# A change to a kernel

A Trainium2 kernel in raw Bass. Each change is traced through the code before it is run; then its result is given, and at the end why.

## The inputs

From the reference program:

~~~python
kernel_name = 'mk_rec_standalone_d1_rec_r8_2362e5'
_drawn_inputs = setup_inputs
def setup_inputs(seed: int=0):
    np.random.seed(seed)
    _w = jnp.asarray
    def _rec_inputs():
        import jax
        import jax.numpy as jnp
        _rk = jax.random.key(seed)
        r_x = 8.71811e-05 + 1.00005 * jax.random.normal(jax.random.fold_in(_rk, 1), (512, 39, 16), jnp.float32)
        return r_x
    r_x = _rec_inputs()
    def _L0_rec_setup():
        import jax, jax.numpy as jnp
        import numpy as np
        B, F, D = (1024, 39, 16)
        HIDDEN = [128, 128, 128]
        def _cin(x, Ws, bs):
            F0 = x.shape[1]
            h = x
            outs = []
            n = len(Ws)
            for i, (W, b) in enumerate(zip(Ws, bs)):
                L = W.shape[-1]
                Fk = h.shape[1]
                Wr = W.reshape(F0, Fk, L)
                z = jnp.einsum('bfd,bgd->bfgd', x, h)
                cur = jax.nn.relu(jnp.einsum('bfgd,fgl->bld', z, Wr) + b[None, :, None])
                if i != n - 1:
                    h = cur[:, :L // 2]
                    direct = cur[:, L // 2:]
                else:
                    direct = cur
                outs.append(direct)
            return jnp.concatenate(outs, axis=1).sum(-1)
        key = jax.random.key(seed)
        ks = jax.random.split(key, 8)
        x = jax.random.normal(ks[0], (B, F, D), dtype=jnp.float32)
        field_nums = [F]
        Ws, bs = ([], [])
        for i, L in enumerate(HIDDEN):
            fan_in = field_nums[0] * field_nums[-1]
            lim = np.sqrt(6.0 / fan_in)
            Ws.append(jax.random.uniform(ks[1 + i], (fan_in, L), jnp.float32, -lim, lim))
            bs.append(jnp.zeros((L,), jnp.float32))
            field_nums.append(L // 2)
        return {'x': x, 'W0': Ws[0], 'W1': Ws[1], 'W2': Ws[2], 'b0': bs[0], 'b1': bs[1], 'b2': bs[2]}
    _L0_rec_all = _L0_rec_setup()
    _L0_rec_in = {k: v for k, v in _L0_rec_all.items() if k in ('W0', 'W1', 'W2', 'b0', 'b1', 'b2')}
    del _L0_rec_all
    return {'r_x': r_x, 'L0_rec_W0': _L0_rec_in['W0'], 'L0_rec_W1': _L0_rec_in['W1'], 'L0_rec_W2': _L0_rec_in['W2'], 'L0_rec_b0': _L0_rec_in['b0'], 'L0_rec_b1': _L0_rec_in['b1'], 'L0_rec_b2': _L0_rec_in['b2']}
def setup_inputs(seed=0):
    import zlib
    import numpy as np
    out = dict(_drawn_inputs(seed))
    spreads = {'L0_rec_b0': (0.0, 0.1), 'L0_rec_b1': (0.0, 0.1), 'L0_rec_b2': (0.0, 0.1)}
    factors = {}
    for name, (base, spread) in spreads.items():
        noise = np.random.default_rng([zlib.crc32(name.encode()), seed]).standard_normal(out[name].shape)
        drawn = base * np.exp(spread * noise) if base else spread * noise
        out[name] = jnp.asarray(drawn.astype(out[name].dtype))
    for name, factor in factors.items():
        out[name] = (out[name] * factor).astype(out[name].dtype)
    return out
~~~

## The kernel

This version passes the check below.

~~~python
from contextlib import ExitStack
import concourse.bass as bass
from concourse import mybir
F32 = mybir.dt.float32
F32R = mybir.dt.float32r
ALU = mybir.AluOpType
ACT = mybir.ActivationFunctionType
P = 128
B = 512
D = 16
F = 39
L = 128
H = L // 2
GROUP = 2
XLOAD = 2
SHIFTS = F // 2 + 1
TILES = {0: 7, 1: 20, 2: 20}
RING = 8
LAG = {0: 5, 1: 7, 2: 7}
PAIR_ROWS = 3 * F
VV, PP, PN, N = (2, 0, 0), (0, 2, 0), (0, 1, 1), (0, 0, 1)
PS = PP
MIX = {0: [VV, PN, PP, N],
       1: [VV, PN, PP, PN, VV, PN, PP, PN, PN, PS],
       2: [PP, PN, VV, PN, PP, PN, VV, PN, PN, PS]}
HALF = F // 2
TAIL = 6
ORDER = [*range(8), 9, 8]
STEPS = ([(1, g, 0) for g in ORDER] + [(2, g, -1) for g in ORDER[TAIL:]]
         + [(0, g, 1) for g in range(4)] + [(2, g, 0) for g in ORDER[:TAIL]])
STEP = {(layer, g): s for s, (layer, g, _) in enumerate(STEPS)}
A_LAST, B_LAST, C_LAST = STEP[1, ORDER[-1]], STEP[2, ORDER[-1]], STEP[0, 3]
STEADY = 1
assert len(STEPS) % RING == 0
def steps_of(i):
    if not isinstance(i, int):
        return list(range(len(STEPS)))
    return [s for s, (_, _, off) in enumerate(STEPS) if 0 <= i + off < D]
def tally(counts):
    total, at = 0, {}
    for i in range(-1, D + 1):
        for s in steps_of(i):
            total += counts(*MIX[STEPS[s][0]][STEPS[s][1]])
            at[i, s] = total
    each = sum(counts(*MIX[layer][g]) for layer, g, _ in STEPS)
    def after(i, s):
        if isinstance(i, int):
            return at[i, s]
        return (i - STEADY) * each + at[STEADY, s]
    return after
groups_over = tally(lambda v, p, n: 1)
vect_over = tally(lambda v, p, n: int(v > 0))
pool_over = tally(lambda v, p, n: int(p > 0))
rounded_over = tally(lambda v, p, n: int(v + p > 0))
def slot_of(i, s):
    return (groups_over(i if isinstance(i, int) else STEADY, s) - 1) % RING
def zh_at(slot):
    return slot // 2 * 3 + slot % 2 * 2
def tiles_of(layer, g):
    return min(GROUP, TILES[layer] - GROUP * g)
SPLIT, NATIVE = {}, {}
for _layer in (0, 1, 2):
    for _t in range(TILES[_layer]):
        _v, _p, _n = MIX[_layer][_t // GROUP]
        assert _v + _p + _n == tiles_of(_layer, _t // GROUP)
        assert _v + _p - (_layer > 0 and _t // GROUP == HALF // GROUP) <= 2 - STEP[_layer, _t // GROUP] % 2
        _to = SPLIT if _t % GROUP < _v + _p else NATIVE
        _to[_layer, _t] = len(_to)
W2_STAGED = [6, 7, 8, 9, STEP[0, 0]]
W2_ROUNDED = [8, 9, STEP[0, 0], STEP[0, 1], STEP[0, 2]]
ODD_NATIVE = {layer: [t for ly, t in NATIVE if ly == layer and t % 4 != 3] for layer in MIX}
W_LOADS = {layer: 4 + len(ODD_NATIVE[layer]) for layer in MIX}
SPLIT_GROUPS = {layer: sum(v + p > 0 for v, p, _ in MIX[layer]) for layer in MIX}
def cin_kernel(nc, x, x_halves, w0a, w0b, w1, w2, b, ident_dram, out):
    with ExitStack() as ctx:
        def sb(name, shape, dt):
            return ctx.enter_context(nc.sbuf_tensor(name, shape, dt))
        def pb(name, shape):
            return ctx.enter_context(nc.psum_tensor(name, shape, F32))
        def sem(name):
            return ctx.enter_context(nc.semaphore(name))
        xb = [sb(f"xb{k}", [P, TILES[1], B], F32) for k in range(2)]
        xr = sb("xr", [P, TILES[0], B], F32)
        x3 = sb("x3", [P, B], F32)
        with nc.sbuf_tensor("z", [P, RING, GROUP, B], F32) as z:
            pass
        zl = sb("zl", [P, RING, GROUP, B], F32R)
        zh = sb("zh", [P, RING // 2 * 3, B], F32R)
        zh_half = {n: sb(f"zh_half{n}", [P, B], F32R) for n in (1, 2)}
        wh = sb("wh", [P, len(SPLIT), L], F32R)
        wl = sb("wl", [P, len(SPLIT), L], F32R)
        wn = sb("wn", [P, len(NATIVE), L], F32)
        direct01 = sb("direct01", [P, B], F32)
        direct2 = sb("direct2", [P, B], F32)
        sum01 = sb("sum01", [P, B], F32)
        sum2 = sb("sum2", [P, B], F32)
        bias = sb("bias", [P, 3], F32)
        ident = sb("ident", [P, P], F32)
        acc = {n: pb(f"acc{n}", [P, B]) for n in (0, 1, 2)}
        h = {1: pb("h_in1", [P, B]), 2: pb("h_in2", [P, B]), 0: pb("x3p", [P, B])}
        zv = pb("zv", [P, 2, B])
        stage = xb[1][:].rearrange("p t (a l) -> p (t a) l", l=L)
        stage_at = {0: 2 * TILES[0], 1: 3 * TILES[0], 2: B // L * (2 * TAIL)}
        assert stage_at[1] + TILES[1] <= stage_at[2] <= B // L * TILES[1] - TILES[2]
        x_in = [[sem(f"x_in{k}_{g}") for g in range(5)] for k in range(2)]
        xr_in = [sem(f"xr_in{g}") for g in range(2)]
        x3_in = sem("x3_in")
        x3_ready = sem("x3_ready")
        w0_in, w_in = sem("w0_in"), {1: sem("w1_in"), 2: sem("w2_in")}
        bias_in, ident_in = sem("bias_in"), sem("ident_in")
        w0_folded, w0_native = sem("w0_folded"), sem("w0_native")
        w_rounded, w_split = sem("w_rounded"), {n: sem(f"w{n}_split") for n in (0, 1, 2)}
        z_made = sem("z_made")
        zh_ready = sem("zh_ready")
        vect_split, pool_split = sem("vect_split"), sem("pool_split")
        group_used = sem("group_used")
        h_ready = {1: sem("h1_ready"), 2: sem("h2_ready")}
        acc_read = {n: sem(f"acc{n}_read") for n in (0, 1, 2)}
        sums_zero = sem("sums_zero")
        before_half = {n: sem(f"before_half{n}") for n in (1, 2)}
        added01, added2 = sem("added01"), sem("added2")
        turned, out_ready, out_done = sem("turned"), sem("out_ready"), sem("out_done")
        def rows(layer):
            return PAIR_ROWS if layer == 0 else P
        block = ctx.enter_context(nc.Block())
        @block.sync
        def _(sp):
            wide = XLOAD * GROUP
            x_loads = TILES[1] // wide
            def load_x(chunk, par, q):
                for half in range(2):
                    src = x_halves[chunk, half, wide * q, :]
                    src = bass.AP(tensor=src.tensor, offset=src.offset, ap=[[0, H], [1, wide * B]])
                    sp.dma_start(xb[par][half * H:(half + 1) * H, wide * q:wide * (q + 1), :].rearrange("p t n -> p (t n)"),
                                 src).then_inc(x_in[par][q], 16)
            def load_shifted(chunk, q):
                t0, n = wide * q, min(wide, TILES[0] - wide * q)
                for j in range(3):
                    src = x[chunk, 3 * t0 + j, :]
                    src = bass.AP(tensor=src.tensor, offset=src.offset, ap=[[B, F], [3 * B, n], [1, B]])
                    sp.dma_start(xr[j * F:(j + 1) * F, t0:t0 + n, :], src).then_inc(xr_in[q], 16)
            def load_x3(chunk):
                for j in range(3):
                    sp.dma_start(x3[j * F:(j + 1) * F, :], x[chunk, 0:F, :]).then_inc(x3_in, 16)
            def iteration(i, par):
                first, last = (i == 0, i == D - 2) if isinstance(i, int) else (False, False)
                if not last:
                    sp.wait_ge(x3_ready, i + 2)
                    load_x3(i + 2)
                for q in range(x_loads):
                    g = max(XLOAD * q, XLOAD * q + 1, key=ORDER.index)
                    if first:
                        split = 1 if g < TAIL else 2
                        sp.wait_ge(w_split[split], SPLIT_GROUPS[split])
                    elif g < TAIL:
                        sp.wait_ge(z_made, groups_over(i - 1, STEP[2, g]))
                    else:
                        sp.wait_ge(z_made, groups_over(i, STEP[2, g]))
                    load_x(i + 1, 1 - par, q)
                if not last:
                    for q in range(2):
                        sp.wait_ge(z_made, groups_over(i, STEP[0, XLOAD * q + 1]))
                        load_shifted(i + 2, q)
            def load_weights(layer, w):
                whole = TILES[layer] - 1
                sp.dma_start(stage[:, stage_at[layer]:stage_at[layer] + whole, :],
                             w[0:whole * P, :].rearrange("(t p) l -> p t l", p=P)).then_inc(w_in[layer], 16)
                for half in range(2):
                    sp.dma_start(stage[half * H:(half + 1) * H, stage_at[layer] + HALF, :],
                                 w[whole * P:F * H, :]).then_inc(w_in[layer], 16)
                at, n = NATIVE[layer, 3], whole // 4
                assert [NATIVE[layer, 4 * k + 3] for k in range(n)] == list(range(at, at + n))
                src = w[3 * P:4 * P, :]
                src = bass.AP(tensor=src.tensor, offset=src.offset, ap=[[L, P], [4 * P * L, n], [1, L]])
                sp.dma_start(wn[:, at:at + n, :], src).then_inc(w_in[layer], 16)
                for t in ODD_NATIVE[layer]:
                    sp.dma_start(wn[:, NATIVE[layer, t], :], w[t * P:(t + 1) * P, :]).then_inc(w_in[layer], 16)
            load_x3(0)
            for q in range(2):
                load_shifted(0, q)
            load_weights(1, w1)
            sp.dma_start(bias[:], b).then_inc(bias_in, 16)
            for q in range(2):
                load_x(0, 0, q)
            sp.wait_ge(x3_ready, 1)
            load_x3(1)
            load_x(0, 0, 2)
            load_weights(2, w2)
            for q in range(3, x_loads):
                load_x(0, 0, q)
            for q in range(2):
                sp.wait_ge(z_made, groups_over(-1, STEP[0, XLOAD * q + 1]))
                load_shifted(1, q)
            sp.dma_start(ident[:], ident_dram).then_inc(ident_in, 16)
            iteration(0, 0)
            with sp.Fori(0, (D - 4) // 2) as pair:
                iteration(2 * pair + 1, 1)
                iteration(2 * pair + 2, 0)
            iteration(D - 3, 1)
            iteration(D - 2, 0)
            sp.wait_ge(out_ready, 2)
            sp.dma_start(out.rearrange("(k p) c -> p k c", p=P),
                         z[:, 0, 0:2, :].rearrange("p a (k c) -> p (a k) c", c=2 * L)).then_inc(out_done, 16)
            sp.wait_ge(out_done, 16)
        @block.vector
        def _(dve):
            def split_weights(layer, groups):
                for g in groups:
                    v, p, _ = MIX[layer][g]
                    if v + p:
                        at = SPLIT[layer, GROUP * g]
                        s0 = stage_at[layer] + GROUP * g
                        dve.tensor_tensor(wl[:, at:at + v + p, :], stage[:, s0:s0 + v + p, :],
                                          wh[:, at:at + v + p, :].bitcast(F32), ALU.subtract).then_inc(w_split[layer], 1)
            def make(i, s, par):
                layer, g, off = STEPS[s]
                v, _, _ = MIX[layer][g]
                rw, n, slot = rows(layer), tiles_of(layer, g), slot_of(i, s)
                over = groups_over(i, s)
                if layer == 0:
                    dve.wait_ge(xr_in[g // XLOAD], 48 * (i + 2))
                    if g == 0:
                        dve.wait_ge(x3_ready, i + 2)
                else:
                    nth = (i + off) // 2 if isinstance(i, int) else (i + off - (par + off) % 2) // 2
                    dve.wait_ge(x_in[(par + off) % 2][g // XLOAD], 32 * (nth + 1))
                    if g == 0:
                        dve.wait_ge(h_ready[layer], 2 * (i + 1))
                if v:
                    if not (isinstance(i, int) and vect_over(i, s) == 1):
                        dve.wait_ge(vect_split, vect_over(i, s) - 1)
                    to = zv[0:rw, 0:n, :]
                else:
                    if not (isinstance(i, int) and over <= RING):
                        dve.wait_ge(group_used, over - RING)
                    to = z[0:rw, slot, 0:n, :]
                t0 = GROUP * g
                xs = xr if layer == 0 else xb[(par + off) % 2]
                dve.tensor_tensor(to, xs[0:rw, t0:t0 + n, :], h[layer][0:rw, :].unsqueeze(1).to_broadcast([rw, n, B]),
                                  ALU.mult).then_inc(z_made, 1)
            def split(i, s):
                rw, slot = rows(STEPS[s][0]), slot_of(i, s)
                dve.wait_ge(zh_ready, rounded_over(i, s))
                dve.tensor_tensor(zl[0:rw, slot, :, :], zv[0:rw, :, :],
                                  zh[0:rw, zh_at(slot):zh_at(slot) + 2, :].bitcast(F32),
                                  ALU.subtract).then_inc(vect_split, 1)
            def iteration(i, par):
                waiting = None
                for s in steps_of(i):
                    if isinstance(i, int) and i == 0 and s in W2_ROUNDED:
                        two = W2_ROUNDED.index(s)
                        dve.wait_ge(w_rounded, SPLIT_GROUPS[0] + SPLIT_GROUPS[1] + 2 * two + 2)
                        split_weights(2, (2 * two, 2 * two + 1))
                    make(i, s, par)
                    if waiting is not None:
                        split(i, waiting)
                    layer, g, _ = STEPS[s]
                    waiting = s if MIX[layer][g][0] else None
                assert waiting is None
            dve.memset(sum01[:], 0.0).then_inc(sums_zero, 1)
            dve.memset(sum2[:], 0.0).then_inc(sums_zero, 1)
            dve.wait_ge(w0_in, 32)
            folded = stage_at[0]
            dve.tensor_tensor(stage[:, folded:folded + TILES[0], :], stage[:, 0:TILES[0], :],
                              stage[:, TILES[0]:2 * TILES[0], :], ALU.add).then_inc(w0_folded, 1)
            dve.wait_ge(w0_folded, 1)
            for (layer, t), at in NATIVE.items():
                if layer == 0:
                    dve.tensor_copy(wn[:, at, :], stage[:, folded + t, :]).then_inc(w0_native, 1)
            dve.wait_ge(w_rounded, SPLIT_GROUPS[0])
            split_weights(0, range(4))
            iteration(-1, 1)
            dve.wait_ge(w_rounded, SPLIT_GROUPS[0] + SPLIT_GROUPS[1])
            split_weights(1, range(10))
            iteration(0, 0)
            with dve.Fori(0, (D - 4) // 2) as pair:
                iteration(2 * pair + 1, 1)
                iteration(2 * pair + 2, 0)
            iteration(D - 3, 1)
            iteration(D - 2, 0)
            iteration(D - 1, 1)
            iteration(D, 0)
            dve.wait_ge(turned, 1)
            dve.tensor_copy(z[:, 0, 0:2, :].rearrange("p a (k c) -> p (a k) c", c=2 * L)[:, :, 0:L],
                            acc[1][:].rearrange("p (k c) -> p k c", c=L)).then_inc(out_ready, 1)
        @block.scalar
        def _(act):
            def round_weights(layer, groups):
                for g in groups:
                    v, p, _ = MIX[layer][g]
                    if v + p:
                        at = SPLIT[layer, GROUP * g]
                        s0 = stage_at[layer] + GROUP * g
                        act.activation(wh[:, at:at + v + p, :], stage[:, s0:s0 + v + p, :], ACT.Copy).then_inc(w_rounded, 1)
            def round_products(i, s):
                layer, g, _ = STEPS[s]
                v, p, _ = MIX[layer][g]
                rw, slot, k = rows(layer), slot_of(i, s), v + p
                if k == 0:
                    return
                if not (isinstance(i, int) and groups_over(i, s) <= RING):
                    act.wait_ge(group_used, groups_over(i, s) - RING)
                act.wait_ge(z_made, groups_over(i, s))
                if layer and g == HALF // GROUP:
                    act.activation(zh[:, zh_at(slot), :], z[:, slot, 0, :], ACT.Copy)
                    act.activation(zh_half[layer][H:P, :], z[H:P, slot, 1, :], ACT.Copy)
                    act.activation(zl[0:H, slot, 1, :], z[0:H, slot, 1, :], ACT.Copy).then_inc(zh_ready, 1)
                    return
                src = zv[0:rw, 0:k, :] if v else z[0:rw, slot, 0:k, :]
                act.activation(zh[0:rw, zh_at(slot):zh_at(slot) + k, :], src, ACT.Copy).then_inc(zh_ready, 1)
            def relu_out(layer, i, h_free, group, direct):
                act.wait_ge(group_used, group)
                if layer == 1 and not (isinstance(i, int) and i < 1):
                    act.wait_ge(added01, i)
                if h_free is not None:
                    act.wait_ge(z_made, h_free)
                for half in range(2):
                    act.activation(h[layer + 1][half * H:(half + 1) * H, :], acc[layer][0:H, :], ACT.Relu,
                                   bias=bias[0:H, layer:layer + 1]).then_inc(h_ready[layer + 1], 1)
                act.activation(direct, acc[layer][H:L, :], ACT.Relu,
                               bias=bias[H:L, layer:layer + 1]).then_inc(acc_read[layer], 1)
            def relu_last(i):
                act.wait_ge(group_used, groups_over(i, B_LAST))
                if not (isinstance(i, int) and i < 2):
                    act.wait_ge(added2, i - 1)
                act.activation(direct2[:], acc[2][:], ACT.Relu, bias=bias[:, 2:3]).then_inc(acc_read[2], 1)
            def copy_x3(i, g_done):
                act.wait_ge(x3_in, 48 * (i + 3))
                if g_done is not None:
                    act.wait_ge(z_made, g_done)
                act.activation(h[0][0:PAIR_ROWS, :], x3[0:PAIR_ROWS, :], ACT.Copy).then_inc(x3_ready, 1)
            def iteration(i, par):
                number = isinstance(i, int)
                for s in steps_of(i):
                    if number and i == 0 and s in W2_STAGED:
                        act.wait_ge(w_in[2], 16 * W_LOADS[2])
                        two = W2_STAGED.index(s)
                        round_weights(2, (2 * two, 2 * two + 1))
                    if s == A_LAST + LAG[1] or (number and i == D - 1 and s == STEP[2, 0]):
                        relu_out(1, i, None if number and i < 1 else groups_over(i, B_LAST),
                                 groups_over(i, A_LAST), direct01[H:L, :])
                    if s == B_LAST + LAG[2] and not (number and i < 1):
                        relu_last(i)
                    if s == C_LAST + LAG[0] and not (number and i > D - 2):
                        relu_out(0, i, groups_over(i, A_LAST), groups_over(i, C_LAST), direct01[0:H, :])
                    round_products(i, s)
                    if s == C_LAST and not (number and i >= D - 2):
                        copy_x3(i, groups_over(i, C_LAST))
            act.dma_start(stage[:, 0:TILES[0], :], w0a).then_inc(w0_in, 16)
            act.dma_start(stage[:, TILES[0]:2 * TILES[0], :], w0b).then_inc(w0_in, 16)
            act.wait_ge(x3_in, 48)
            act.activation(h[0][0:PAIR_ROWS, :], x3[0:PAIR_ROWS, :], ACT.Copy).then_inc(x3_ready, 1)
            act.wait_ge(w0_folded, 1)
            round_weights(0, range(4))
            for s in steps_of(-1):
                round_products(-1, s)
            act.wait_ge(w_in[1], 16 * W_LOADS[1])
            round_weights(1, range(10))
            act.wait_ge(bias_in, 16)
            act.wait_ge(sums_zero, 2)
            relu_out(0, -1, None, groups_over(-1, C_LAST), sum01[0:H, :])
            copy_x3(-1, groups_over(-1, C_LAST))
            iteration(0, 0)
            with act.Fori(0, (D - 4) // 2) as pair:
                iteration(2 * pair + 1, 1)
                iteration(2 * pair + 2, 0)
            iteration(D - 3, 1)
            iteration(D - 2, 0)
            iteration(D - 1, 1)
            iteration(D, 0)
            relu_last(D)
            act.wait_ge(turned, 2)
            act.activation(z[:, 0, 0:2, :].rearrange("p a (k c) -> p (a k) c", c=2 * L)[:, :, L:2 * L],
                           acc[2][:].rearrange("p (k c) -> p k c", c=L), ACT.Copy).then_inc(out_ready, 1)
        @block.gpsimd
        def _(pool):
            def split_products(i, s):
                layer, g, _ = STEPS[s]
                _, p, _ = MIX[layer][g]
                rw, slot = rows(layer), slot_of(i, s)
                if p == 0:
                    return
                pool.wait_ge(zh_ready, rounded_over(i, s))
                if layer and g == HALF // GROUP:
                    pool.tensor_tensor(zl[:, slot, 0, :], z[:, slot, 0, :], zh[:, zh_at(slot), :].bitcast(F32),
                                       ALU.subtract).then_inc(before_half[layer], 1)
                    pool.wait_ge(before_half[layer], i + 2 - layer)
                    pool.tensor_tensor(zl[H:P, slot, 1, :], z[H:P, slot, 1, :], zh_half[layer][H:P, :].bitcast(F32),
                                       ALU.subtract).then_inc(pool_split, 1)
                    pool.wait_ge(pool_split, pool_over(i, s))
                    return
                hi = zh[0:rw, zh_at(slot):zh_at(slot) + p, :]
                pool.tensor_tensor(zl[0:rw, slot, 0:p, :], z[0:rw, slot, 0:p, :], hi.bitcast(F32),
                                   ALU.subtract).then_inc(pool_split, 1)
            def add_last(i):
                pool.wait_ge(acc_read[2], i)
                if not (isinstance(i, int) and i < 2):
                    pool.wait_ge(added2, i - 1)
                pool.tensor_tensor(sum2[:], sum2[:], direct2[:], ALU.add).then_inc(added2, 1)
            def add_first(i):
                number = isinstance(i, int)
                lo = 0
                pool.wait_ge(acc_read[1], i + 1)
                if number and i == D - 1:
                    lo = H
                    pool.wait_ge(pool_split, pool_over(D, STEP[2, TAIL]))
                else:
                    pool.wait_ge(acc_read[0], i + 2)
                if not (number and i < 1):
                    pool.wait_ge(added01, i)
                pool.tensor_tensor(sum01[lo:L, :], sum01[lo:L, :], direct01[lo:L, :], ALU.add).then_inc(added01, 1)
            def iteration(i, par):
                number = isinstance(i, int)
                for s in steps_of(i):
                    split_products(i, s)
                    if s == 3 and not (number and i < 1):
                        add_first(i - 1)
                    if s == B_LAST + LAG[2] + 1 and not (number and i < 1):
                        add_last(i)
            for s in steps_of(-1):
                split_products(-1, s)
            pool.wait_ge(acc_read[0], 1)
            iteration(0, 0)
            with pool.Fori(0, (D - 4) // 2) as pair:
                iteration(2 * pair + 1, 1)
                iteration(2 * pair + 2, 0)
            iteration(D - 3, 1)
            iteration(D - 2, 0)
            iteration(D - 1, 1)
            for s in steps_of(D):
                split_products(D, s)
                if s == STEP[2, TAIL]:
                    add_first(D - 1)
                    pool.wait_ge(added01, D)
            add_last(D)
        @block.tensor
        def _(pe):
            def group(i, s):
                layer, g, _ = STEPS[s]
                v, p, _ = MIX[layer][g]
                slot, n = slot_of(i, s), tiles_of(layer, g)
                number = isinstance(i, int)
                first, last = g == 0, s in (A_LAST, B_LAST, C_LAST)
                if first:
                    before_it = i + 1 if layer == 0 else i
                    if not (number and before_it < 1):
                        pe.wait_ge(acc_read[layer], before_it)
                    if number and i == (-1 if layer == 0 else 0):
                        pe.wait_ge(w_split[layer], SPLIT_GROUPS[layer])
                        if layer == 0:
                            pe.wait_ge(w0_native, sum(ly == 0 for ly, _ in NATIVE))
                        else:
                            pe.wait_ge(w_in[layer], 16 * W_LOADS[layer])
                def depth(t):
                    return min(PAIR_ROWS, F * SHIFTS - PAIR_ROWS * t) if layer == 0 else min(P, F * H - P * t)
                order = [*range(v + p, n), *range(v + p)]
                for k in order:
                    if k == v + p:
                        pe.wait_ge(z_made, groups_over(i, s))
                    elif k == 0 and v:
                        pe.wait_ge(vect_split, vect_over(i, s))
                    elif k == 0:
                        pe.wait_ge(pool_split, pool_over(i, s))
                    t = GROUP * g + k
                    d = depth(t)
                    if k >= v + p:
                        terms = [(wn[0:d, NATIVE[layer, t], :], z[0:d, slot, k, :])]
                    else:
                        at = SPLIT[layer, t]
                        if layer and t == HALF:
                            terms = [(wh[:, at, :], zl[:, slot, k, :]), (wl[0:H, at, :], zl[0:H, slot, k, :])]
                        else:
                            hi, lo = zh[0:d, zh_at(slot) + k, :], zl[0:d, slot, k, :]
                            terms = [(wh[0:d, at, :], hi), (wl[0:d, at, :], hi), (wh[0:d, at, :], lo)]
                    for m, (w, zz) in enumerate(terms):
                        mm = pe.matmul(acc[layer][:], w, zz, start=first and k == order[0] and m == 0,
                                       stop=last and k == order[-1] and m == len(terms) - 1)
                mm.then_inc(group_used, 1)
            def iteration(i, par):
                for s in steps_of(i):
                    group(i, s)
            iteration(-1, 1)
            iteration(0, 0)
            with pe.Fori(0, (D - 4) // 2) as pair:
                iteration(2 * pair + 1, 1)
                iteration(2 * pair + 2, 0)
            iteration(D - 3, 1)
            iteration(D - 2, 0)
            iteration(D - 1, 1)
            iteration(D, 0)
            pe.wait_ge(ident_in, 16)
            for layer, total, added, count in ((1, sum01, added01, D), (2, sum2, added2, D)):
                pe.wait_ge(added, count)
                pe.wait_ge(acc_read[layer], D)
                for k in range(B // P):
                    mm = pe.transpose(acc[layer][:, k * L:(k + 1) * L], total[:, k * P:(k + 1) * P], ident[:])
                mm.then_inc(turned, 1)
def kernel(**inputs):
    import numpy as np
    import concourse.bacc as bacc
    from concourse.bass_utils import run_bass_kernel_spmd
    xc = np.ascontiguousarray(inputs["r_x"]).transpose(2, 1, 0)
    xc = np.ascontiguousarray(np.concatenate([xc, xc], axis=1))
    w0 = np.ascontiguousarray(inputs["L0_rec_W0"])
    w0a = np.zeros((P, TILES[0], L), w0.dtype)
    w0b = np.zeros((P, TILES[0], L), w0.dtype)
    for s in range(SHIFTS):
        f = np.arange(F)
        g = (f + s) % F
        at = slice((s % 3) * F, (s % 3 + 1) * F)
        w0a[at, s // 3] = w0[f * F + g]
        if s:
            w0b[at, s // 3] = w0[g * F + f]
    halves = np.stack([xc[:, 0:F:2], xc[:, [*range(1, F, 2), F - 1]]], axis=1)
    arrays = {"x": xc, "x_halves": halves, "w0a": w0a, "w0b": w0b, "w1": inputs["L0_rec_W1"], "w2": inputs["L0_rec_W2"],
              "b": np.stack([inputs[f"L0_rec_b{n}"] for n in range(3)], axis=1),
              "ident": np.eye(P, dtype=np.float32)}
    arrays = {f"in_{k}": np.ascontiguousarray(v) for k, v in arrays.items()}
    nc = bacc.Bacc("TRN2", target_bir_lowering=False, num_devices=1)
    args = [nc.dram_tensor(k, v.shape, mybir.dt.from_np(v.dtype), kind="ExternalInput").ap()
            for k, v in arrays.items()]
    args.append(nc.dram_tensor("out", (B, 2 * L), F32, kind="ExternalOutput").ap())
    cin_kernel(nc, *args)
    return run_bass_kernel_spmd(nc, [arrays], core_ids=[0]).results[0]["out"]
~~~

## The check

Each version is built for the chip and then run in the instruction-level simulator with its race detector on. The run must end, and the outputs must be finite and agree with the reference within bounds. A version can fail by a data race, a semaphore race, a deadlock, NaN or inf, wrong values, a read of memory that it has not written, or a refusal by the build. The simulator fills memory that was never written with NaN and refuses most reads of bytes that still belong to an earlier tile.

## Change 1, to the kernel above

~~~diff
--- before.py
+++ after.py
@@ -415,7 +415,7 @@
                     split_products(i, s)
                     if s == 3 and not (number and i < 1):
                         add_first(i - 1)
-                    if s == B_LAST + LAG[2] + 1 and not (number and i < 1):
+                    if s == B_LAST + LAG[2] + 3 and not (number and i < 1):
                         add_last(i)
             for s in steps_of(-1):
                 split_products(-1, s)
~~~

### Trace

1. The one hunk is in the GpSimd `iteration`. It moves the call `add_last(i)` from `s == B_LAST + LAG[2] + 1` to `s == B_LAST + LAG[2] + 3`. It touches `sum2`, `direct2`, the semaphores `acc_read[2]` and `added2`, and the place of the add among the `split_products` calls.

2. Step numbers. `ORDER = [0..7, 9, 8]` and `TAIL = 6`. Steps 0-9 are layer 1 (off 0), so `A_LAST = 9`. Steps 10-13 are layer 2 groups 6, 7, 9, 8 (off -1), so `B_LAST = 13`. Steps 14-17 are layer 0 (off +1), so `C_LAST = 17`. Steps 18-23 are layer 2 groups 0-5 (off 0). With `LAG[2] = 7`, the call moves from s = 21 to s = 23. ScalarE's `relu_last(i)` stays at s = 20.

3. Is step 23 present in every trip that needs it? Step 23 is (2, 5, 0), kept when `0 <= i < 16`, the same condition as step 21, (2, 3, 0).
- i = 0: the step exists and the call is skipped by `number and i < 1`.
- i = 1 to 12: symbolic trips run all 24 steps.
- i = 13, 14, 15: the step is present. In trip 15 only steps 14-17 drop out.
- `add_last(D)` follows the loop separately.
That gives 15 + 1 = 16 increments of `added2`, which meets `pe.wait_ge(added, count)` with count 16.

4. Is `direct2` written before it is read? `add_last(i)` opens with `pool.wait_ge(acc_read[2], i)`. `relu_last(i)` writes `direct2[:]` and increments `acc_read[2]` on that activation. `relu_last(1)` gives 1, `relu_last(8)` gives 8, `relu_last(16)` gives 16. The wait names the right writer wherever the call stands.

5. Can the next relu overwrite `direct2` before the later add reads it? `relu_last(i)` has `act.wait_ge(added2, i - 1)` for i ≥ 2 and for every symbolic i. `relu_last(2)` needs `add_last(1)` done, `relu_last(9)` needs `add_last(8)`, and `relu_last(16)` needs `add_last(15)`. The symbolic first trip waits for `added2 >= 0`, with no earlier reader. The same line keeps `acc_read[2]` from reaching i + 1 before the pool has passed its wait for i, so no other increment can meet that wait.

6. Does the later position close a cycle? Before `add_last(i)` the pool now also runs `split_products` for steps 22 and 23. Step 22 is `MIX[2][4] = PN` and step 23 is `MIX[2][5] = PN`, each with p = 1. Each waits `zh_ready >= rounded_over(i, s)`, raised by ScalarE's `round_products(i, 22)` and `(i, 23)`. These come after `relu_last(i)` on ScalarE, which needs only `add_last(i - 1)` from the previous trip. It also needs step 22 for `relu_out(0, ...)`, at `C_LAST + LAG[0] = 22`, which has no `added2` wait. The waiter on `add_last(i)` is `relu_last(i + 1)`, at step 20 of the next trip, or after `iteration(D, 0)` for i = 15. Nothing that steps 22 and 23 of trip i need lies that far ahead. In the other direction, `add_last(i)` waits on `relu_last(i)`, issued at ScalarE step 20, needing PE group 13 of trip i, which needs pool splits up to step 13 only. The waits form no loop.

7. Neighbours on GpSimd. The Trainium skill, "GPSIMD Engine Reference", warns that consecutive Pool instructions are no barrier between cores. The add now follows the step 23 split, which touches `zl`, `z` and `zh`. It precedes the next trip's first split. In trip 16 that is step 10, group 6, `VV`, with p = 0, then step 11. None of these touches `sum2` or `direct2`. Successive adds on `sum2` are ordered by `pool.wait_ge(added2, i - 1)`. For `add_last(16)` that value is 15, raised by `add_last(15)` at step 23 of trip 15.

8. First read of `sum2`. VectorE's memset increments `sums_zero`. ScalarE waits `sums_zero >= 2` before `relu_out(0, -1, ...)` and so before `relu_last(1)`, whose increment the pool waits for. The memset is ordered ahead of `add_last(1)` through that chain.

9. Other pool waits. `add_first(i - 1)` at s = 3 uses `added01`, `acc_read[0]` and `acc_read[1]`. The `pool_split` counts come from `pool_over` and do not count the add. The final transpose of `sum2` waits `added2 >= 16` and `acc_read[2] >= 16`. The order of summation over chunks is the same as before, so the values do not move. No buffer, operand or space changes.

10. Weighing. Every access of the moved add is ordered by its own semaphores and not by its position, the count of adds stays 16, and no cycle appears. The riskiest access is the later read of `direct2` against the next relu's write, closed by `act.wait_ge(added2, i - 1)` in `relu_last`. The version is expected to pass.

Verdict before the run: it passes the check (chance of passing: 96 in 100).

### Result

The version failed with a data race.

~~~text
RaceCondition: Serialization hazard (Pool instruction with Q7 core 4 reading SBUF partitions 64-79 then Pool instruction with Q7 core 0 reading SBUF partitions 64-79): the earlier instruction is Pool instruction #351 and engine Pool is only synchronized with Pool instructions through #350 when the current instruction issues; two Q7 cores both reading, or both writing, the same 16 SBUF partitions at the same time can corrupt data and hang the Pool engine (seen on trn2 hardware). Make the Pool engine wait for the earlier instruction's completion before it issues the current one.
Earlier instruction:
I-2214 :  PL TensorTensor wait:S[added2]>=14 out=[dt.float32@sum2_set:[[512, 128], [1, 512]]] in=[dt.float32@sum2_set:[[512, 128], [1, 512]], dt.float32@direct2_set:[[512, 128], [1, 512]]] op=AluOpType.add  update:S[added2]++1
Current instruction:
I-2218 :  PL TensorTensor wait:S[added01]>=15 out=[dt.float32@sum01_set+32768:[[512, 64], [1, 512]]] in=[dt.float32@sum01_set+32768:[[512, 64], [1, 512]], dt.float32@direct01_set+32768:[[512, 64], [1, 512]]] op=AluOpType.add  update:S[added01]++1
~~~

## Trying a fix

The earlier instruction, #351, is `add_last(15)`: a full-height add, whose core 4 reads partitions 64-79. The current one is `add_first(D - 1)` with `lo = H`: its cores count from partition 64, so core 0 reads 64-79. Its wait for `pool_over(D, STEP[2, TAIL])` ends at the split of step 23 in trip 15, because step 10 of trip 16 is `VV` and adds none. At step 21 `add_last(15)` preceded that split and was covered; the line moving it to step 23 puts it after, so synchronization stops at #350. A repair must wait for `added2` to reach 15 before the half-height add. The tail branch of `add_first` suffices: the other pool instructions that start at `H`, the half splits, directly follow a `before_half` wait and precede a `pool_split` wait.

~~~diff
--- before.py
+++ after.py
@@ -405,4 +405,5 @@
                     lo = H
                     pool.wait_ge(pool_split, pool_over(D, STEP[2, TAIL]))
+                    pool.wait_ge(added2, i)
                 else:
                     pool.wait_ge(acc_read[0], i + 2)
~~~

With `i = 15`, the new wait needs the fifteenth `added2` increment, which is that of `add_last(15)` itself, already issued, so it can end and orders the two core mappings. The sixteenth increment comes from `add_last(D)`, after the wait in pool order, so no semaphore race arises. Counts, operands and values stay. A hidden second fault is unlikely, since the moved add meets only full-start instructions elsewhere. Chance of passing: 95 in 100.

The patched version passed the check.

The run confirms that waiting for `added2` to reach 15 clears the reported pair and that the check then passes; the patched version was not run on a chip. The patch cures the fault and keeps the move to step 23. It gives up only the overlap of `add_last(15)` with `add_first(D - 1)`, which was the hazard. The same wait could stand in the tail loop, just before `add_first(D - 1)`; that placement was not run. The "must" before the patch is too strong: a wait for a Pool compute instruction issued between the two adds, or an explicit drain there, would order the pair as well.

## Why change 1 failed

The deciding rule comes from the message: two Q7 cores must not both read, or both write, the same 16 SBUF partitions at the same time, whatever the tensor. Before the change the pair was protected by position: the add stood ahead of the splits of steps 22 and 23, so the `pool_split` wait in `add_first` covered it as well.

The message reports harm seen on trn2. This kernel was not run on a chip.

The trace in hindsight. Step 7 went wrong: "It precedes the next trip's first split. In trip 16 that is step 10, group 6, `VV`, with p = 0, then step 11." It listed only splits. The printed tail loop has `if s == STEP[2, TAIL]:` with `add_first(D - 1)` under it, so the next Pool instruction after `add_last(15)` is that add.

The step then cleared them with "None of these touches `sum2` or `direct2`", assuming that different tensors cannot conflict. Step 9 named the semaphores of `add_first` only for the call at s = 3 and never visited the `i == D - 1` branch. Counting which instruction meets that branch's `pool_split` wait would have shown the moved add falling outside.

Step 10 is therefore false where it says "Every access of the moved add is ordered by its own semaphores and not by its position": the order of its reads against those of `add_first(D - 1)` had rested on its position ahead of the splits that the `pool_split` wait in `add_first` covers. That pair, not `direct2` against the next relu, was the riskiest access.

Step 6 is also false in one place: `MIX[2][4]` is `PP` with p = 2, not `PN`. Its finding of no cycle is unaffected.

To carry over. When a GpSimd instruction moves in its stream, list the Pool instructions that can follow it, in every trip and in the tail code, up to the first wait that covers it. If one of them has an operand that starts at another partition, so that two different cores would both read, or both write, the same 16 partitions, check that a wait before it needs the completion of the moved instruction or of a Pool compute instruction issued after it, or that an explicit drain stands between them.
